# A change to a kernel

A Trainium2 kernel in raw Bass. Each change is traced through the code before it is run; then its result is given, and at the end why.

## The inputs

From the reference program:

~~~python
kernel_name = 'mk_adaln_ffn_d1_seqx_r8_603a12'
~~~

The reference program's inputs, by name, type and shape:

~~~text
x: float32 [128, 32, 512]
cond_128: float32 [128, 128]
L0_cond_W0: float32 [128, 128]
L0_cond_b0: float32 [128]
L0_cond_W1: float32 [128, 128]
L0_cond_b1: float32 [128]
L0_cond_W2: float32 [128, 8]
L0_cond_b2: float32 [8]
L0_cond_weight: float32 [8, 32, 32, 1]
L0_cond_bias_k: float32 [8, 32]
L0_ffn_w_gate: float32 [1376, 512]
L0_ffn_w_up: float32 [1376, 512]
L0_ffn_w_down: float32 [512, 1376]
~~~

## The kernel

This version passes the check below.

~~~python
import concourse.bass as bass
from concourse import mybir
from contextlib import ExitStack
P = 128
GROUP = 32
B, C, D = 128, 32, 512
BT = P // C
TILES = B // BT
K = 8
F = 1376
FG = 44
FP = FG * GROUP
SLICES = [16, 16, 12]
OFF = [0, 512, 1024]
DG = D // GROUP
DC = D // P
FC = FP // P
ROWS = (F + P - 1) // P
LAST = F - (ROWS - 1) * P
EXP16 = 0x7F80
MIN16 = 27 << 7
BIAS16 = 7 << 7
QMAX = 240.0
def adaln_mx_ffn(nc, x, cond, W0, b0, W1, b1, W2, b2, cw, cb, wg, wu, wd, out):
    f32, bf16, f8 = mybir.dt.float32, mybir.dt.bfloat16, mybir.dt.float8e4
    i32, i16 = mybir.dt.int32, mybir.dt.int16
    ALU, ACT, AX = mybir.AluOpType, mybir.ActivationFunctionType, mybir.AxisListType
    x_rows = x.rearrange("(t b) c d -> (b c) t d", b=BT)
    out_rows = out.rearrange("(t b) c d -> (b c) t d", b=BT)
    with ExitStack() as ctx:
        def sb(name, shape, dt):
            return ctx.enter_context(nc.sbuf_tensor(name, shape, dt))
        def pb(name, shape, dt):
            return ctx.enter_context(nc.psum_tensor(name, shape, dt))
        def sem(name):
            return ctx.enter_context(nc.semaphore(name))
        X = sb("X", [P, TILES * D], f32)
        wgT = sb("wgT", [P, DC, FP], bf16)
        wuT = sb("wuT", [P, DC, FP], bf16)
        wdT = sb("wdT", [P, FC, D], bf16)
        RING = 4
        wnat = sb("wnat", [P, RING, 2, D], f32)
        dnat = sb("dnat", [P, DC, FP], f32)
        wq8 = sb("wq8", [P, FP], f8)
        wq16 = sb("wq16", [P, FP], bf16)
        wd16 = sb("wd16", [P, FP], bf16)
        wmax = sb("wmax", [P, FG], f32)
        wexp = sb("wexp", [P, FG], i16)
        wsc = sb("wsc", [P, 3, FG], bf16)
        winv = sb("winv", [P, FG], f32)
        identf = sb("identf", [P, P], f32)
        ident = sb("ident", [P, P], bf16)
        bdmask = sb("bdmask", [P, BT, C], f32)
        pick_t = sb("pick_t", [P, TILES], f32)
        pick_b = sb("pick_b", [P, BT], f32)
        condn = sb("condn", [P, P], f32)
        condT = sb("condT", [P, P], f32)
        w0s = sb("w0s", [P, P], f32)
        w1s = sb("w1s", [P, P], f32)
        w2s = sb("w2s", [P, K], f32)
        b0c = sb("b0c", [P, 1], f32)
        b1c = sb("b1c", [P, 1], f32)
        b2r = sb("b2r", [P, K], f32)
        h0T = sb("h0T", [P, P], f32)
        h1T = sb("h1T", [P, P], f32)
        logit = sb("logit", [P, K], f32)
        lmax = sb("lmax", [P, 1], f32)
        eatt = sb("eatt", [P, K], f32)
        esum = sb("esum", [P, 1], f32)
        erec = sb("erec", [P, 1], f32)
        att = sb("att", [P, K], f32)
        attm = sb("attm", [P, BT, K], f32)
        attR = sb("attR", [BT * K, TILES], f32)
        cwbd = sb("cwbd", [BT * K, C, P], f32)
        cbbd = sb("cbbd", [BT * K, P], f32)
        aggT = sb("aggT", [P, TILES, C], f32)
        abias = sb("abias", [P, TILES], f32)
        bd = sb("bd", [P, BT, C], f32)
        c32 = sb("c32", [P, D], f32)
        xmax = sb("xmax", [P, DG], f32)
        xexp = sb("xexp", [P, DG], i16)
        xsc = sb("xsc", [P, DG], bf16)
        xinv = sb("xinv", [P, DG], f32)
        xq8 = sb("xq8", [P, D], f8)
        xq16 = sb("xq16", [P, D], bf16)
        xd16 = sb("xd16", [P, D], bf16)
        xT = sb("xT", [P, 2, DC, P], bf16)
        h32 = sb("h32", [P, 2, FP], f32)
        hmax = sb("hmax", [P, FG], f32)
        hexp = sb("hexp", [P, FG], i16)
        hsc = sb("hsc", [P, 2, FG], bf16)
        hinv = sb("hinv", [P, FG], f32)
        hq8 = sb("hq8", [P, FP], f8)
        hq16 = sb("hq16", [P, FP], bf16)
        hd16 = sb("hd16", [P, FP], bf16)
        hT = sb("hT", [P, FC, P], bf16)
        yo = sb("yo", [P, 2, D], f32)
        G = [pb(f"G{n}", [P, 512], f32) for n in range(2)]
        U = [pb(f"U{n}", [P, 512], f32) for n in range(2)]
        Y = pb("Y", [P, 512], f32)
        CP = pb("CP", [P, 512], f32)
        TA = pb("TA", [P, 1024], bf16)
        TB = pb("TB", [P, 1024], bf16)
        GB, YB = G[0][:, :].bitcast(bf16), Y[:, :].bitcast(bf16)
        AGG = 6
        x_first, x_rest = sem("x_first"), sem("x_rest")
        cond_in, cwb_in, mlp_in = sem("cond_in"), sem("cwb_in"), sem("mlp_in")
        w_in = [sem(f"w_in{n}") for n in range(RING)]
        d_in = [sem(f"d_in{n}") for n in range(4)]
        pool_c = sem("pool_c")
        logit_r, pad_r = sem("logit_r"), sem("pad_r")
        dve_c = sem("dve_c")
        act_c = sem("act_c")
        pe_c = sem("pe_c")
        wmax_r, wexp_r, wsc_r, winv_r = sem("wmax_r"), sem("wexp_r"), sem("wsc_r"), sem("winv_r")
        wa_r, wconv_r, wclamp_r, wq_r, wt_r, wt_out = (sem(n) for n in (
            "wa_r", "wconv_r", "wclamp_r", "wq_r", "wt_r", "wt_out"))
        gu_r = sem("gu_r")
        silu_r = sem("silu_r")
        mul_r = sem("mul_r")
        hmax_r = sem("hmax_r")
        hexp_r, hsc_r, hinv_r = sem("hexp_r"), sem("hsc_r"), sem("hinv_r")
        ha_r = sem("ha_r")
        hconv_r, hclamp_r = sem("hconv_r"), sem("hclamp_r")
        hq_r = sem("hq_r")
        ht_r = sem("ht_r")
        ht_out = sem("ht_out")
        y_r, yo_r = sem("y_r"), sem("yo_r")
        bd_r, c_r, c_out = sem("bd_r"), sem("c_r"), sem("c_out")
        xmax_r, xexp_r, xsc_r, xinv_r = sem("xmax_r"), sem("xexp_r"), sem("xsc_r"), sem("xinv_r")
        xa_r, xconv_r, xclamp_r, xq_r = sem("xa_r"), sem("xconv_r"), sem("xclamp_r"), sem("xq_r")
        xt_r, xt_out = sem("xt_r"), sem("xt_out")
        hclamp_go, xclamp_go, hconv_go, xconv_go = (sem(n) for n in (
            "hclamp_go", "xclamp_go", "hconv_go", "xconv_go"))
        stored = [sem(f"stored{n}") for n in range(2)]
        block = ctx.enter_context(nc.Block())
        def gj(ap, g):
            return ap.rearrange("p (g j) -> p g j", g=g)
        def jg(ap, g):
            return ap.rearrange("p (j g) -> p g j", g=g)
        def per_group(ap, g):
            return ap.unsqueeze(2).broadcast_to([P, g, GROUP])
        def wide(ap):
            return ap[:, 0:1024].rearrange("p (s j g) -> p s j g", s=2, g=16)
        def wide_scale(ap):
            return ap[:, 0:32].rearrange("p (s g) -> p s g", s=2).unsqueeze(2).broadcast_to([P, 2, GROUP, 16])
        def tail(ap):
            return ap[:, 1024:FP].rearrange("p (j g) -> p j g", g=12)
        def tail_scale(ap):
            return ap[:, 32:FG].unsqueeze(1).broadcast_to([P, GROUP, 12])
        def wide_groups(ap):
            return ap[:, 0:1024].rearrange("p (s j g) -> p s g j", s=2, g=16)
        def wide_natural(ap):
            return ap[:, 0:1024].rearrange("p (s g j) -> p s g j", s=2, g=16)
        def upper(ap):
            return ap.bitcast(i16).rearrange("p (n two) -> p n two", two=2)[:, :, 1]
        def pairs(n):
            return n + max(0, n - ROWS)
        def blocks(n):
            return 2 * min(n, ROWS) + 3 * max(0, n - ROWS)
        class At:
            def __init__(self, base, reg=None):
                self.base, self.reg, self.par = base, reg, base % 2
            def lin(self, k, c):
                v = k * self.base + c
                return v if self.reg is None else self.reg * (2 * k) + v
            def has(self, d):
                return self.reg is not None or 0 <= self.base + d < TILES
        def wait(eng, s, at, k, c):
            if at.reg is not None or k * at.base + c > 0:
                eng.wait_ge(s, at.lin(k, c))
        def pass_waits(eng, s):
            eng.sem_inc(s, 1)
        def prologue(weights, events, step):
            events["mlp"]()
            for n in range(ROWS + 6):
                weights(n)
                for name, after in (("logits", 1), ("softmax", 2), ("spread", 3), ("aggregate", 9)):
                    if n == after:
                        events[name]()
                for i, after in ((-3, 9), (-2, 10), (-1, 11), (0, 12), (1, 14), (2, 16)):
                    if n == after:
                        step(At(i))
        nothing = {name: lambda: None for name in ("mlp", "logits", "softmax", "spread", "aggregate")}
        def run(eng, step):
            step(At(3))
            with eng.Fori(0, (TILES - 8) // 2) as r:
                for u in range(2):
                    step(At(4 + u, r))
            for i in range(TILES - 4, TILES + 3):
                step(At(i))
        def scales(dve, mx, ex, sc, inv, mx_r, mx_n, ex_r, sc_r, inv_r, used_r, used_n, at, k):
            def exponent():
                wait(dve, mx_r, at, *mx_n)
                dve.tensor_scalar(ex, upper(mx), EXP16, None, ALU.bitwise_and).then_inc(ex_r, 1)
            def scale():
                wait(dve, ex_r, at, 1, k)
                dve.tensor_scalar(sc.bitcast(i16), ex, float(MIN16), float(-BIAS16), ALU.max, ALU.add).then_inc(sc_r, 1)
            def inverse():
                wait(dve, sc_r, at, 1, k)
                wait(dve, used_r, at, *used_n)
                dve.tensor_scalar(inv.bitcast(i32), sc.bitcast(i16), -65536.0, float(254 << 23),
                                  ALU.mult, ALU.add).then_inc(inv_r, 1)
            return exponent, scale, inverse
        @block.sync
        def _(sp):
            def load_rows(r):
                n = P if r < ROWS - 1 else LAST
                if r >= RING:
                    sp.wait_ge(wclamp_r, r - RING + 1)
                for m, w in enumerate((wg, wu)):
                    sp.dma_start(wnat[0:n, r % RING, m, :], w[r * P:r * P + n, :]).then_inc(w_in[r % RING], 16)
            for r in range(RING):
                load_rows(r)
            sp.dma_start(X[:, 0:4 * D].rearrange("p (t d) -> p t d", d=D), x_rows[:, 0:4, :]).then_inc(x_first, 16)
            for r in range(RING, ROWS):
                load_rows(r)
            sp.wait_ge(pool_c, 3)
            for n in range(DC):
                sp.dma_start(dnat[:, n, 0:F], wd[n * P:(n + 1) * P, :]).then_inc(d_in[n], 16)
            for n in range(4, TILES, 4):
                sp.dma_start(X[:, n * D:(n + 4) * D].rearrange("p (t d) -> p t d", d=D),
                             x_rows[:, n:n + 4, :]).then_inc(x_rest, 16)
            def step(at):
                if at.has(-3):
                    wait(sp, yo_r, at, 1, -2)
                    slot = (at.par + 1) % 2
                    sp.dma_start(out_rows[:, bass.ds(at.lin(1, -3), 1), :],
                                 yo[:, slot:slot + 1, :]).then_inc(stored[slot], 16)
            prologue(lambda n: None, nothing, step)
            run(sp, step)
            for n in range(2):
                sp.wait_ge(stored[n], 16 * (TILES // 2 + 1))
        @block.gpsimd
        def _(pool):
            pool.memset(dnat[:, :, F:FP], 0.0).then_inc(pool_c, 1)
            pool.memset(identf[:, :], 0.0).then_inc(pool_c, 1)
            pool.memset(ident[:, :], 0.0).then_inc(pool_c, 1)
            pool.wait_ge(pool_c, 3)
            pool.affine_select(out=identf[:, :], in_=identf[:, :], compare_op=ALU.not_equal, fill=1.0,
                               base=0, pattern=[[-1, P]], channel_multiplier=1).then_inc(pool_c, 1)
            pool.affine_select(out=ident[:, :], in_=ident[:, :], compare_op=ALU.not_equal, fill=1.0,
                               base=0, pattern=[[-1, P]], channel_multiplier=1).then_inc(pool_c, 1)
            pool.memset(cwbd[:, :, :], 0.0).then_inc(pool_c, 1)
            pool.memset(cbbd[:, :], 0.0).then_inc(pool_c, 1)
            pool.memset(bdmask[:, :, :], 0.0).then_inc(pool_c, 1)
            pool.wait_ge(pool_c, 8)
            for bl in range(BT):
                pool.memset(bdmask[C * bl:C * bl + C, bl, :], 1.0).then_inc(pool_c, 1)
                pool.wait_ge(pool_c, 9 + bl)
            def weights(n):
                if n >= ROWS + 4:
                    return
                pool.wait_ge(winv_r, n + 1)
                if n < ROWS:
                    v, g = wnat[:, n % RING, :, :].rearrange("p m (g j) -> p (m g) j", j=GROUP), 2 * DG
                else:
                    v, g = gj(dnat[:, n - ROWS, :], FG), FG
                pool.tensor_tensor(v, v, per_group(winv[:, 0:g], g), ALU.mult).then_inc(wa_r, 1)
            def step(at):
                if at.has(-1):
                    wait(pool, hinv_r, at, 1, 0)
                    h = h32[:, (at.par + 1) % 2, :]
                    pool.tensor_tensor(wide(h), wide(h), wide_scale(hinv[:, :]), ALU.mult).then_inc(ha_r, 1)
                    pool.tensor_tensor(tail(h), tail(h), tail_scale(hinv[:, :]), ALU.mult).then_inc(ha_r, 1)
                if at.has(2):
                    wait(pool, xinv_r, at, 1, 3)
                    v = gj(c32[:, :], DG)
                    pool.tensor_tensor(v, v, per_group(xinv[:, :], DG), ALU.mult).then_inc(xa_r, 1)
                if at.has(3):
                    if at.base == -3:
                        pool.wait_ge(dve_c, 12)
                        pool.wait_ge(pool_c, 12)
                    wait(pool, c_r, at, 1, 3)
                    pool.tensor_tensor(bd[:, :, :], aggT[:, bass.ds(at.lin(1, 3), 1), :].broadcast_to([P, BT, C]),
                                       bdmask[:, :, :], ALU.mult).then_inc(bd_r, 1)
            prologue(weights, nothing, step)
            run(pool, step)
        @block.scalar
        def _(act):
            act.dma_start(condn[:, :], cond).then_inc(cond_in, 16)
            act.dma_start(w0s[:, :], W0).then_inc(mlp_in, 16)
            act.dma_start(b0c[:, :], b0.rearrange("(p a) -> p a", a=1)).then_inc(mlp_in, 16)
            act.dma_start(w1s[:, :], W1).then_inc(mlp_in, 16)
            act.dma_start(b1c[:, :], b1.rearrange("(p a) -> p a", a=1)).then_inc(mlp_in, 16)
            act.dma_start(w2s[:, :], W2).then_inc(mlp_in, 16)
            act.dma_start(b2r[:, :], b2.rearrange("(a k) -> a k", a=1).broadcast_to([P, K])).then_inc(mlp_in, 16)
            def mlp():
                act.wait_ge(mlp_in, 96)
                act.wait_ge(pe_c, 2)
                act.activation(h0T[:, :], Y[:, 0:P], ACT.Gelu, bias=b0c[:, 0:1]).then_inc(act_c, 1)
                act.wait_ge(pe_c, 3)
                act.activation(h1T[:, :], Y[:, 0:P], ACT.Gelu, bias=b1c[:, 0:1]).then_inc(act_c, 1)
                act.wait_ge(pool_c, 7)
                for bl in range(BT):
                    act.dma_start(cwbd[K * bl:K * bl + K, :, C * bl:C * bl + C], cw).then_inc(cwb_in, 16)
                    act.dma_start(cbbd[K * bl:K * bl + K, C * bl:C * bl + C], cb).then_inc(cwb_in, 16)
            def logits():
                act.wait_ge(dve_c, 5)
                act.activation(eatt[:, :], logit[:, :], ACT.Exp, accum_out=esum[:, 0:1]).then_inc(act_c, 1)
            def weights(n):
                if 1 <= n < ROWS + 5:
                    width = 2 * D if n - 1 < ROWS else FP
                    act.wait_ge(wclamp_r, pairs(n))
                    if n > 1:
                        act.wait_ge(wq_r, pairs(n - 1))
                    act.activation(wq16[:, 0:width], wq8[:, 0:width], ACT.Copy).then_inc(wconv_r, 1)
                if n >= 2:
                    rows_out(n - 2) if n - 2 < ROWS else down_out(n - 2 - ROWS)
            def rows_out(r):
                s = min(r // 4, 2)
                g, g0 = SLICES[s], 4 * r - OFF[s] // GROUP
                for m, (bank, wT) in enumerate(((TA, wgT), (GB, wuT))):
                    act.wait_ge(wt_r, 2 * r + m + 1)
                    dst = wT[:, :, OFF[s]:OFF[s] + g * GROUP].rearrange("p k (j g) -> p k g j", g=g)
                    act.activation(dst[:, :, g0:g0 + 4, :],
                                   bank[:, 0:DC * P].rearrange("p (k g j) -> p k g j", k=DC, g=4),
                                   ACT.Copy).then_inc(wt_out, 1)
            def down_out(n):
                for s in range(3):
                    w = 2 * ROWS + 3 * n + s
                    act.wait_ge(wt_r, w + 1)
                    nb = SLICES[s] // 4
                    bank = (TA, YB)[w % 2]
                    act.activation(wdT[:, 4 * s:4 * s + nb, n * P:(n + 1) * P],
                                   bank[:, 0:nb * P].rearrange("p (c n) -> p c n", n=P), ACT.Copy).then_inc(wt_out, 1)
            def silu(at, s):
                wait(act, gu_r, at, 3, s + 1)
                wait(act, hclamp_r, at, 1, -1)
                o, w = OFF[s], SLICES[s] * GROUP
                act.activation(h32[:, at.par, o:o + w], G[(at.par + s) % 2][:, 0:w], ACT.Silu).then_inc(silu_r, 1)
            def rows_t(at, s):
                wait(act, ht_r, at, 3, s - 5)
                if s == 0:
                    wait(act, y_r, at, 1, -2)
                nb = SLICES[s] // 4
                act.activation(hT[:, 4 * s:4 * s + nb, :],
                               (TA, TB, TA)[s][:, 0:nb * P].rearrange("p (c n) -> p c n", n=P),
                               ACT.Copy).then_inc(ht_out, 1)
            def step(at):
                if at.has(0):
                    silu(at, 0)
                if at.has(-2):
                    rows_t(at, 0)
                    rows_t(at, 1)
                if at.has(0):
                    silu(at, 1)
                if at.has(-2):
                    rows_t(at, 2)
                if at.has(1):
                    wait(act, xt_r, at, 1, 2)
                    wait(act, gu_r, at, 3, 0)
                    act.activation(xT[:, (at.par + 1) % 2, :, :],
                                   TB[:, 0:DC * P].rearrange("p (c n) -> p c n", n=P), ACT.Copy).then_inc(xt_out, 1)
                if at.has(0):
                    silu(at, 2)
                if at.has(-1):
                    wait(act, hclamp_r, at, 1, 0)
                    wait(act, hq_r, at, 2, -2)
                    pass_waits(act, hconv_go)
                    act.activation(hq16[:, :], hq8[:, :], ACT.Copy).then_inc(hconv_r, 1)
                if at.has(3):
                    if at.base == -3:
                        act.wait_ge(dve_c, 12)
                    wait(act, c_r, at, 1, 4)
                    wait(act, xclamp_r, at, 1, 3)
                    act.activation(c32[:, :], CP[:, :], ACT.Identity,
                                   bias=abias[:, bass.ds(at.lin(1, 3), 1)]).then_inc(c_out, 1)
                if at.has(2):
                    wait(act, xclamp_r, at, 1, 3)
                    wait(act, xq_r, at, 1, 2)
                    pass_waits(act, xconv_go)
                    act.activation(xq16[:, :], xq8[:, :], ACT.Copy).then_inc(xconv_r, 1)
            prologue(weights, {**nothing, "mlp": mlp, "logits": logits}, step)
            run(act, step)
        @block.vector
        def _(dve):
            for n in range(2):
                dve.sem_inc(stored[n], 16)
            dve.wait_ge(pool_c, 5)
            ib = identf[:, :].rearrange("p (t b) -> p t b", b=BT)
            dve.tensor_reduce(pick_t[:, :], ib, AX.X, ALU.add).then_inc(dve_c, 1)
            dve.tensor_reduce(pick_b[:, :], ib.rearrange("p t b -> p b t"), AX.X, ALU.add).then_inc(dve_c, 1)
            def mlp():
                dve.wait_ge(pe_c, 1)
                dve.tensor_copy(condT[:, :], Y[:, 0:P]).then_inc(dve_c, 1)
            def logits():
                dve.wait_ge(pe_c, 4)
                dve.wait_ge(mlp_in, 96)
                dve.tensor_tensor(logit[:, :], Y[:, 0:K], b2r[:, :], ALU.add).then_inc(logit_r, 1)
                dve.wait_ge(logit_r, 1)
                dve.tensor_reduce(lmax[:, :], logit[:, :], AX.X, ALU.max).then_inc(dve_c, 1)
                dve.wait_ge(dve_c, 4)
                dve.tensor_scalar(logit[:, :], logit[:, :], lmax[:, 0:1], None, ALU.subtract).then_inc(dve_c, 1)
            def softmax():
                dve.wait_ge(act_c, 3)
                dve.reciprocal(erec[:, :], esum[:, :]).then_inc(dve_c, 1)
                dve.wait_ge(dve_c, 6)
                dve.tensor_scalar(att[:, :], eatt[:, :], erec[:, 0:1], None, ALU.mult).then_inc(dve_c, 1)
                dve.wait_ge(dve_c, 7)
                dve.tensor_tensor(attm[:, :, :], att[:, :].unsqueeze(1).broadcast_to([P, BT, K]),
                                  pick_b[:, :].unsqueeze(2).broadcast_to([P, BT, K]), ALU.mult).then_inc(dve_c, 1)
            def spread():
                dve.wait_ge(pe_c, 5)
                dve.tensor_copy(attR[:, :], Y[0:BT * K, 0:TILES]).then_inc(dve_c, 1)
            def aggregate():
                dve.wait_ge(pe_c, 6)
                dve.tensor_copy(aggT[:, :, 0:16].rearrange("p t o -> p o t"),
                                U[0][:, :].rearrange("p (o t) -> p o t", t=TILES)).then_inc(dve_c, 1)
                dve.tensor_copy(aggT[:, :, 16:32].rearrange("p t o -> p o t"),
                                U[1][:, :].rearrange("p (o t) -> p o t", t=TILES)).then_inc(dve_c, 1)
                dve.tensor_copy(abias[:, :], Y[:, 0:TILES]).then_inc(dve_c, 1)
            def pad_rows():
                slot = (ROWS - 1) % RING
                dve.wait_ge(wclamp_r, ROWS - RING)
                dve.memset(wnat[LAST:P, slot, :, :], 0.0).then_inc(pad_r, 1)
                dve.wait_ge(pad_r, 1)
            def tile_scales(n):
                down = n - ROWS
                g = 2 * DG if down < 0 else FG
                if down < 0:
                    if n == ROWS - 1:
                        pad_rows()
                    dve.wait_ge(w_in[n % RING], 32 * (n // RING + 1))
                    src = wnat[:, n % RING, :, :].rearrange("p m (g j) -> p (m g) j", j=GROUP)
                else:
                    dve.wait_ge(d_in[down], 16)
                    src = gj(dnat[:, down, :], FG)
                dve.tensor_reduce(wmax[:, 0:g], src, AX.X, ALU.max, apply_absolute_value=True).then_inc(wmax_r, 1)
                return scales(dve, wmax[:, 0:g], wexp[:, 0:g], wsc[:, n % 3, 0:g], winv[:, 0:g], wmax_r, (1, 1),
                              wexp_r, wsc_r, winv_r, wa_r, (1, 0), At(n), 1)
            def round8(n):
                dve.wait_ge(wa_r, n + 1)
                if n:
                    dve.wait_ge(wconv_r, n)
                src = wnat[:, n % RING, :, :].rearrange("p m d -> p (m d)") if n < ROWS else dnat[:, n - ROWS, :]
                dve.tensor_scalar(wide_groups(wq8[:, :]), wide_natural(src), QMAX, -QMAX, ALU.min, ALU.max,
                                  saturate=False).then_inc(wclamp_r, 1)
                if n >= ROWS:
                    dve.tensor_scalar(jg(wq8[:, 1024:FP], 12), gj(src[:, 1024:FP], 12), QMAX, -QMAX, ALU.min, ALU.max,
                                      saturate=False).then_inc(wclamp_r, 1)
            def rescale(n):
                dve.wait_ge(wconv_r, n + 1)
                if n:
                    dve.wait_ge(wt_r, blocks(n))
                sc = wsc[:, n % 3, :]
                dve.tensor_tensor(wide(wd16[:, :]), wide(wq16[:, :]), wide_scale(sc), ALU.mult).then_inc(wq_r, 1)
                if n >= ROWS:
                    dve.tensor_tensor(tail(wd16[:, :]), tail(wq16[:, :]), tail_scale(sc), ALU.mult).then_inc(wq_r, 1)
            def weights(n):
                steps = tile_scales(n) if n < ROWS + 4 else ()
                for k, part in enumerate(steps):
                    part()
                    if k == 0 and n >= 2:
                        rescale(n - 2)
                if n >= ROWS + 4:
                    rescale(n - 2)
                if 1 <= n < ROWS + 5:
                    round8(n - 1)
            def mul(at, s):
                wait(dve, silu_r, at, 3, s + 1)
                o, w = OFF[s], SLICES[s] * GROUP
                dve.tensor_tensor(h32[:, at.par, o:o + w], h32[:, at.par, o:o + w], U[(at.par + s) % 2][:, 0:w],
                                  ALU.mult).then_inc(mul_r, 1)
            def step(at):
                h = h32[:, at.par, :]
                if at.has(-3):
                    wait(dve, y_r, at, 1, -2)
                    slot = (at.par + 1) % 2
                    n = 16 * ((at.base - 3) // 2 + 1)
                    dve.wait_ge(stored[slot], n if at.reg is None else at.reg * 16 + n)
                    dve.tensor_tensor(yo[:, slot, :], X[:, bass.ds(at.lin(D, -3 * D), D)], Y[:, :],
                                      ALU.add).then_inc(yo_r, 1)
                if at.has(1):
                    wait(dve, xconv_r, at, 1, 2)
                    wait(dve, xt_r, at, 1, 1)
                    dve.tensor_tensor(xd16[:, :].rearrange("p (j g) -> p j g", g=DG),
                                      xq16[:, :].rearrange("p (j g) -> p j g", g=DG),
                                      xsc[:, :].unsqueeze(1).broadcast_to([P, GROUP, DG]), ALU.mult).then_inc(xq_r, 1)
                if at.has(2):
                    wait(dve, c_out, at, 1, 3)
                    dve.tensor_reduce(xmax[:, :], gj(c32[:, :], DG), AX.X, ALU.max,
                                      apply_absolute_value=True).then_inc(xmax_r, 1)
                if at.has(0):
                    mul(at, 0)
                if at.has(2):
                    for part in scales(dve, xmax[:, :], xexp[:, :], xsc[:, :], xinv[:, :], xmax_r, (1, 3),
                                       xexp_r, xsc_r, xinv_r, xa_r, (1, 2), at, 3):
                        part()
                if at.has(0):
                    mul(at, 1)
                if at.has(-1):
                    wait(dve, ha_r, at, 2, 0)
                    wait(dve, hconv_r, at, 1, -1)
                    pass_waits(dve, hclamp_go)
                    dve.tensor_scalar(hq8[:, :], h32[:, (at.par + 1) % 2, :], QMAX, -QMAX, ALU.min, ALU.max,
                                      saturate=False).then_inc(hclamp_r, 1)
                if at.has(0):
                    wait(dve, mul_r, at, 3, 2)
                    dve.tensor_reduce(hmax[:, 0:32].rearrange("p (s g) -> p s g", s=2), wide_groups(h),
                                      AX.X, ALU.max, apply_absolute_value=True).then_inc(hmax_r, 1)
                    mul(at, 2)
                if at.has(2):
                    wait(dve, xa_r, at, 1, 3)
                    wait(dve, xconv_r, at, 1, 2)
                    pass_waits(dve, xclamp_go)
                    dve.tensor_scalar(jg(xq8[:, :], DG), gj(c32[:, :], DG), QMAX, -QMAX, ALU.min, ALU.max,
                                      saturate=False).then_inc(xclamp_r, 1)
                if at.has(0):
                    wait(dve, mul_r, at, 3, 3)
                    dve.tensor_reduce(hmax[:, 32:FG], jg(h[:, 1024:FP], 12), AX.X, ALU.max,
                                      apply_absolute_value=True).then_inc(hmax_r, 1)
                if at.has(0):
                    for part in scales(dve, hmax[:, :], hexp[:, :], hsc[:, at.par, :], hinv[:, :], hmax_r, (2, 2),
                                       hexp_r, hsc_r, hinv_r, ha_r, (2, 0), at, 1):
                        part()
                if at.has(-1):
                    wait(dve, hconv_r, at, 1, 0)
                    wait(dve, ht_r, at, 3, -3)
                    sc = hsc[:, (at.par + 1) % 2, :]
                    dve.tensor_tensor(wide(hd16[:, :]), wide(hq16[:, :]), wide_scale(sc), ALU.mult).then_inc(hq_r, 1)
                    dve.tensor_tensor(tail(hd16[:, :]), tail(hq16[:, :]), tail_scale(sc), ALU.mult).then_inc(hq_r, 1)
            prologue(weights, {"mlp": mlp, "logits": logits, "softmax": softmax, "spread": spread,
                               "aggregate": aggregate}, step)
            run(dve, step)
        @block.tensor
        def _(pe):
            def mlp():
                pe.wait_ge(cond_in, 16)
                pe.wait_ge(pool_c, 5)
                pe.matmul(Y[:, 0:P], condn[:, :], identf[:, :], start=True, stop=True).then_inc(pe_c, 1)
                pe.wait_ge(dve_c, 3)
                pe.wait_ge(mlp_in, 96)
                pe.matmul(Y[:, 0:P], w0s[:, :], condT[:, :], start=True, stop=True).then_inc(pe_c, 1)
                pe.wait_ge(act_c, 1)
                pe.matmul(Y[:, 0:P], w1s[:, :], h0T[:, :], start=True, stop=True).then_inc(pe_c, 1)
                pe.wait_ge(act_c, 2)
                pe.matmul(Y[:, 0:K], h1T[:, :], w2s[:, :], start=True, stop=True).then_inc(pe_c, 1)
            def softmax():
                pe.wait_ge(dve_c, 8)
                pe.matmul(Y[0:BT * K, 0:TILES], attm[:, :, :].rearrange("p b k -> p (b k)"), pick_t[:, :],
                          start=True, stop=True).then_inc(pe_c, 1)
            def spread():
                pe.wait_ge(dve_c, 9)
                pe.wait_ge(cwb_in, 16 * 2 * BT)
                pe.matmul(Y[:, 0:TILES], cbbd[:, :], attR[:, :], start=True, stop=True)
            def weights(n):
                if n >= 2:
                    transposes(n - 2)
                if 4 <= n < 4 + AGG:
                    for o in range((n - 4) * C // AGG, (n - 3) * C // AGG):
                        last = pe.matmul(U[o // 16][:, (o % 16) * TILES:(o % 16 + 1) * TILES], cwbd[:, o, :],
                                         attR[:, :], start=True, stop=True)
                    if n == 3 + AGG:
                        last.then_inc(pe_c, 1)
            def transposes(n):
                pe.wait_ge(wq_r, pairs(n + 1))
                if n < ROWS:
                    for m, bank in enumerate((TA, GB)):
                        if n:
                            pe.wait_ge(wt_out, 2 * n - 1 + m)
                        for k in range(DC):
                            last = pe.transpose(bank[:, k * P:(k + 1) * P], wd16[:, m * D + k * P:m * D + (k + 1) * P],
                                                ident[:, :])
                        last.then_inc(wt_r, 1)
                else:
                    if n == ROWS:
                        pe.wait_ge(dve_c, 12)
                    for s in range(3):
                        w = 2 * ROWS + 3 * (n - ROWS) + s
                        pe.wait_ge(wt_out, w - 1)
                        for k in range(SLICES[s] // 4):
                            o = OFF[s] + k * P
                            last = pe.transpose((TA, YB)[w % 2][:, k * P:(k + 1) * P], wd16[:, o:o + P], ident[:, :])
                        last.then_inc(wt_r, 1)
            def gate_up(at, s):
                wait(pe, mul_r, at, 3, s - 1)
                if s == 0:
                    wait(pe, xt_out, at, 1, 1)
                w = SLICES[s] * GROUP
                slot = (at.par + s) % 2
                for k in range(DC):
                    for bank, wT in ((G[slot], wgT), (U[slot], wuT)):
                        last = pe.matmul(bank[:, 0:w], xT[:, at.par, k, :], wT[:, k, OFF[s]:OFF[s] + w],
                                         start=(k == 0), stop=(k == DC - 1))
                last.then_inc(gu_r, 1)
            def turn(at, s):
                if s == 0:
                    wait(pe, hq_r, at, 2, -2)
                    wait(pe, ht_out, at, 3, -6)
                elif s == 1 and at.has(0):
                    wait(pe, xt_out, at, 1, 1)
                elif s == 1:
                    wait(pe, ht_out, at, 3, -7)
                else:
                    wait(pe, ht_out, at, 3, -5)
                for k in range(SLICES[s] // 4):
                    o = OFF[s] + k * P
                    last = pe.transpose((TA, TB, TA)[s][:, k * P:(k + 1) * P], hd16[:, o:o + P], ident[:, :])
                last.then_inc(ht_r, 1)
            def down(at, s):
                wait(pe, ht_out, at, 3, s - 5)
                if s == 0:
                    wait(pe, yo_r, at, 1, -2)
                for k in range(SLICES[s] // 4):
                    c = 4 * s + k
                    last = pe.matmul(Y[:, :], hT[:, c, :], wdT[:, c, :], start=(c == 0), stop=(c == FC - 1))
                if s == 2:
                    last.then_inc(y_r, 1)
            def step(at):
                if at.base == 0:
                    pe.wait_ge(wt_out, blocks(ROWS))
                if at.base == 2:
                    pe.wait_ge(wt_out, blocks(ROWS + 4))
                if at.has(0):
                    gate_up(at, 0)
                if at.has(-2):
                    turn(at, 0)
                    turn(at, 1)
                if at.has(0):
                    gate_up(at, 1)
                if at.has(-2):
                    down(at, 0)
                    turn(at, 2)
                if at.has(1):
                    wait(pe, xq_r, at, 1, 2)
                    if at.has(-2):
                        wait(pe, ht_out, at, 3, -4)
                    for k in range(DC):
                        last = pe.transpose(TB[:, k * P:(k + 1) * P], xd16[:, k * P:(k + 1) * P], ident[:, :])
                    last.then_inc(xt_r, 1)
                if at.has(0):
                    gate_up(at, 2)
                if at.has(3):
                    if at.base == -3:
                        pe.wait_ge(x_first, 16)
                    if at.base == 1:
                        pe.wait_ge(x_rest, 16 * (TILES // 4 - 1))
                    wait(pe, bd_r, at, 1, 4)
                    wait(pe, c_out, at, 1, 3)
                    pe.matmul(CP[:, :], bd[:, :, :].rearrange("p b o -> p (b o)"), X[:, bass.ds(at.lin(D, 3 * D), D)],
                              start=True, stop=True).then_inc(c_r, 1)
                if at.has(-2):
                    down(at, 1)
                    down(at, 2)
            prologue(weights, {**nothing, "mlp": mlp, "softmax": softmax, "spread": spread}, step)
            run(pe, step)
_INS = ['x', 'cond_128', 'L0_cond_W0', 'L0_cond_b0', 'L0_cond_W1', 'L0_cond_b1', 'L0_cond_W2', 'L0_cond_b2',
        'L0_cond_weight', 'L0_cond_bias_k', 'L0_ffn_w_gate', 'L0_ffn_w_up', 'L0_ffn_w_down']
_OUTS = [((128, 32, 512), 'float32')]
def kernel(**inputs):
    import numpy as _np
    import concourse.bacc as _bacc
    from concourse import mybir as _mybir
    from concourse.bass_utils import run_bass_kernel_spmd as _run
    nc = _bacc.Bacc("TRN2", target_bir_lowering=False, num_devices=1)
    arrays, args = {}, []
    for name in _INS:
        a = _np.ascontiguousarray(inputs[name])
        if name == 'L0_cond_weight':
            a = a.reshape(a.shape[:3])
        arrays[f"in_{name}_dram"] = a
        args.append(nc.dram_tensor(f"in_{name}_dram", a.shape, _mybir.dt.from_np(a.dtype), kind="ExternalInput").ap())
    for i, (shape, dtype) in enumerate(_OUTS):
        dt = _mybir.dt.from_np(_np.dtype(dtype))
        args.append(nc.dram_tensor(f"out_{i}_dram", shape, dt, kind="ExternalOutput").ap())
    adaln_mx_ffn(nc, *args)
    r = _run(nc, [arrays], core_ids=[0])
    return r.results[0]["out_0_dram"]
~~~

## The check

Each version is built for the chip and then run in the instruction-level simulator with its race detector on. The run must end, and the outputs must be finite and agree with the reference within bounds. A version can fail by a data race, a semaphore race, a deadlock, NaN or inf, wrong values, a read of memory that it has not written, or a refusal by the build. The simulator fills memory that was never written with NaN and refuses most reads of bytes that still belong to an earlier tile.

## Change 1, to the kernel above

~~~diff
--- before.py
+++ after.py
@@ -102,9 +102,10 @@
         TA = pb("TA", [P, 1024], bf16)
         TB = pb("TB", [P, 1024], bf16)
         GB, YB = G[0][:, :].bitcast(bf16), Y[:, :].bitcast(bf16)
-        AGG = 6
+        AGG, AGG_AT = 4, 5
         x_first, x_rest = sem("x_first"), sem("x_rest")
-        cond_in, cwb_in, mlp_in = sem("cond_in"), sem("cwb_in"), sem("mlp_in")
+        cond_in, cwb_in = sem("cond_in"), sem("cwb_in")
+        mlp_in = [sem(f"mlp_in{n}") for n in range(3)]
         w_in = [sem(f"w_in{n}") for n in range(RING)]
         d_in = [sem(f"d_in{n}") for n in range(4)]
         pool_c = sem("pool_c")
@@ -171,16 +172,19 @@
                 eng.wait_ge(s, at.lin(k, c))
         def pass_waits(eng, s):
             eng.sem_inc(s, 1)
-        def prologue(weights, events, step):
+        START = (0, 1, 2, "logits", 3, "softmax", 4, "spread", 5, 6, 7, 8, "aggregate", 9, At(-3), 10, At(-2),
+                 11, At(-1), 12)
+        ORDER = START + (At(0), 13, At(1), 14, 15, 16, At(2))
+        AHEAD = START + (13, At(0), 14, At(1), 15, 16, At(2))
+        def prologue(weights, events, step, order):
             events["mlp"]()
-            for n in range(ROWS + 6):
-                weights(n)
-                for name, after in (("logits", 1), ("softmax", 2), ("spread", 3), ("aggregate", 9)):
-                    if n == after:
-                        events[name]()
-                for i, after in ((-3, 9), (-2, 10), (-1, 11), (0, 12), (1, 14), (2, 16)):
-                    if n == after:
-                        step(At(i))
+            for item in order:
+                if isinstance(item, str):
+                    events[item]()
+                elif isinstance(item, int):
+                    weights(item)
+                else:
+                    step(item)
         nothing = {name: lambda: None for name in ("mlp", "logits", "softmax", "spread", "aggregate")}
         def run(eng, step):
             step(At(3))
@@ -227,7 +231,7 @@
                     slot = (at.par + 1) % 2
                     sp.dma_start(out_rows[:, bass.ds(at.lin(1, -3), 1), :],
                                  yo[:, slot:slot + 1, :]).then_inc(stored[slot], 16)
-            prologue(lambda n: None, nothing, step)
+            prologue(lambda n: None, nothing, step, ORDER)
             run(sp, step)
             for n in range(2):
                 sp.wait_ge(stored[n], 16 * (TILES // 2 + 1))
@@ -251,6 +255,10 @@
             def weights(n):
                 if n >= ROWS + 4:
                     return
+                if n == ROWS - 2:
+                    pool.wait_ge(wclamp_r, ROWS - RING)
+                    pool.wait_ge(wa_r, n)
+                    pool.memset(wnat[LAST:P, (ROWS - 1) % RING, :, :], 0.0).then_inc(pad_r, 1)
                 pool.wait_ge(winv_r, n + 1)
                 if n < ROWS:
                     v, g = wnat[:, n % RING, :, :].rearrange("p m (g j) -> p (m g) j", j=GROUP), 2 * DG
@@ -274,19 +282,18 @@
                     wait(pool, c_r, at, 1, 3)
                     pool.tensor_tensor(bd[:, :, :], aggT[:, bass.ds(at.lin(1, 3), 1), :].broadcast_to([P, BT, C]),
                                        bdmask[:, :, :], ALU.mult).then_inc(bd_r, 1)
-            prologue(weights, nothing, step)
+            prologue(weights, nothing, step, AHEAD)
             run(pool, step)
         @block.scalar
         def _(act):
             act.dma_start(condn[:, :], cond).then_inc(cond_in, 16)
-            act.dma_start(w0s[:, :], W0).then_inc(mlp_in, 16)
-            act.dma_start(b0c[:, :], b0.rearrange("(p a) -> p a", a=1)).then_inc(mlp_in, 16)
-            act.dma_start(w1s[:, :], W1).then_inc(mlp_in, 16)
-            act.dma_start(b1c[:, :], b1.rearrange("(p a) -> p a", a=1)).then_inc(mlp_in, 16)
-            act.dma_start(w2s[:, :], W2).then_inc(mlp_in, 16)
-            act.dma_start(b2r[:, :], b2.rearrange("(a k) -> a k", a=1).broadcast_to([P, K])).then_inc(mlp_in, 16)
+            act.dma_start(w0s[:, :], W0).then_inc(mlp_in[0], 16)
+            act.dma_start(b0c[:, :], b0.rearrange("(p a) -> p a", a=1)).then_inc(mlp_in[0], 16)
+            act.dma_start(w1s[:, :], W1).then_inc(mlp_in[1], 16)
+            act.dma_start(b1c[:, :], b1.rearrange("(p a) -> p a", a=1)).then_inc(mlp_in[1], 16)
+            act.dma_start(w2s[:, :], W2).then_inc(mlp_in[2], 16)
+            act.dma_start(b2r[:, :], b2.rearrange("(a k) -> a k", a=1).broadcast_to([P, K])).then_inc(mlp_in[2], 16)
             def mlp():
-                act.wait_ge(mlp_in, 96)
                 act.wait_ge(pe_c, 2)
                 act.activation(h0T[:, :], Y[:, 0:P], ACT.Gelu, bias=b0c[:, 0:1]).then_inc(act_c, 1)
                 act.wait_ge(pe_c, 3)
@@ -371,7 +378,7 @@
                     wait(act, xq_r, at, 1, 2)
                     pass_waits(act, xconv_go)
                     act.activation(xq16[:, :], xq8[:, :], ACT.Copy).then_inc(xconv_r, 1)
-            prologue(weights, {**nothing, "mlp": mlp, "logits": logits}, step)
+            prologue(weights, {**nothing, "mlp": mlp, "logits": logits}, step, ORDER)
             run(act, step)
         @block.vector
         def _(dve):
@@ -386,7 +393,7 @@
                 dve.tensor_copy(condT[:, :], Y[:, 0:P]).then_inc(dve_c, 1)
             def logits():
                 dve.wait_ge(pe_c, 4)
-                dve.wait_ge(mlp_in, 96)
+                dve.wait_ge(mlp_in[2], 32)
                 dve.tensor_tensor(logit[:, :], Y[:, 0:K], b2r[:, :], ALU.add).then_inc(logit_r, 1)
                 dve.wait_ge(logit_r, 1)
                 dve.tensor_reduce(lmax[:, :], logit[:, :], AX.X, ALU.max).then_inc(dve_c, 1)
@@ -410,17 +417,12 @@
                 dve.tensor_copy(aggT[:, :, 16:32].rearrange("p t o -> p o t"),
                                 U[1][:, :].rearrange("p (o t) -> p o t", t=TILES)).then_inc(dve_c, 1)
                 dve.tensor_copy(abias[:, :], Y[:, 0:TILES]).then_inc(dve_c, 1)
-            def pad_rows():
-                slot = (ROWS - 1) % RING
-                dve.wait_ge(wclamp_r, ROWS - RING)
-                dve.memset(wnat[LAST:P, slot, :, :], 0.0).then_inc(pad_r, 1)
-                dve.wait_ge(pad_r, 1)
             def tile_scales(n):
                 down = n - ROWS
                 g = 2 * DG if down < 0 else FG
                 if down < 0:
                     if n == ROWS - 1:
-                        pad_rows()
+                        dve.wait_ge(pad_r, 1)
                     dve.wait_ge(w_in[n % RING], 32 * (n // RING + 1))
                     src = wnat[:, n % RING, :, :].rearrange("p m (g j) -> p (m g) j", j=GROUP)
                 else:
@@ -521,7 +523,7 @@
                     dve.tensor_tensor(wide(hd16[:, :]), wide(hq16[:, :]), wide_scale(sc), ALU.mult).then_inc(hq_r, 1)
                     dve.tensor_tensor(tail(hd16[:, :]), tail(hq16[:, :]), tail_scale(sc), ALU.mult).then_inc(hq_r, 1)
             prologue(weights, {"mlp": mlp, "logits": logits, "softmax": softmax, "spread": spread,
-                               "aggregate": aggregate}, step)
+                               "aggregate": aggregate}, step, AHEAD)
             run(dve, step)
         @block.tensor
         def _(pe):
@@ -530,11 +532,13 @@
                 pe.wait_ge(pool_c, 5)
                 pe.matmul(Y[:, 0:P], condn[:, :], identf[:, :], start=True, stop=True).then_inc(pe_c, 1)
                 pe.wait_ge(dve_c, 3)
-                pe.wait_ge(mlp_in, 96)
+                pe.wait_ge(mlp_in[0], 32)
                 pe.matmul(Y[:, 0:P], w0s[:, :], condT[:, :], start=True, stop=True).then_inc(pe_c, 1)
                 pe.wait_ge(act_c, 1)
+                pe.wait_ge(mlp_in[1], 32)
                 pe.matmul(Y[:, 0:P], w1s[:, :], h0T[:, :], start=True, stop=True).then_inc(pe_c, 1)
                 pe.wait_ge(act_c, 2)
+                pe.wait_ge(mlp_in[2], 32)
                 pe.matmul(Y[:, 0:K], h1T[:, :], w2s[:, :], start=True, stop=True).then_inc(pe_c, 1)
             def softmax():
                 pe.wait_ge(dve_c, 8)
@@ -545,14 +549,14 @@
                 pe.wait_ge(cwb_in, 16 * 2 * BT)
                 pe.matmul(Y[:, 0:TILES], cbbd[:, :], attR[:, :], start=True, stop=True)
             def weights(n):
+                if AGG_AT <= n < AGG_AT + AGG:
+                    for o in range((n - AGG_AT) * C // AGG, (n + 1 - AGG_AT) * C // AGG):
+                        last = pe.matmul(U[o // 16][:, (o % 16) * TILES:(o % 16 + 1) * TILES], cwbd[:, o, :],
+                                         attR[:, :], start=True, stop=True)
+                    if n == AGG_AT + AGG - 1:
+                        last.then_inc(pe_c, 1)
                 if n >= 2:
                     transposes(n - 2)
-                if 4 <= n < 4 + AGG:
-                    for o in range((n - 4) * C // AGG, (n - 3) * C // AGG):
-                        last = pe.matmul(U[o // 16][:, (o % 16) * TILES:(o % 16 + 1) * TILES], cwbd[:, o, :],
-                                         attR[:, :], start=True, stop=True)
-                    if n == 3 + AGG:
-                        last.then_inc(pe_c, 1)
             def transposes(n):
                 pe.wait_ge(wq_r, pairs(n + 1))
                 if n < ROWS:
@@ -643,7 +647,7 @@
                 if at.has(-2):
                     down(at, 1)
                     down(at, 2)
-            prologue(weights, {**nothing, "mlp": mlp, "softmax": softmax, "spread": spread}, step)
+            prologue(weights, {**nothing, "mlp": mlp, "softmax": softmax, "spread": spread}, step, ORDER)
             run(pe, step)
 _INS = ['x', 'cond_128', 'L0_cond_W0', 'L0_cond_b0', 'L0_cond_W1', 'L0_cond_b1', 'L0_cond_W2', 'L0_cond_b2',
         'L0_cond_weight', 'L0_cond_bias_k', 'L0_ffn_w_gate', 'L0_ffn_w_up', 'L0_ffn_w_down']
~~~

### Trace

1. Hunks in order.
- `AGG, AGG_AT = 4, 5`; `mlp_in` split into three semaphores.
- Prologue becomes lists: `ORDER` (SP, ACT, PE) and `AHEAD` (POOL, DVE), which differ after item 12. "logits", "softmax" and "spread" move one later; "aggregate" follows 8.
- POOL: memset of `wnat[96:128, 2]` inside `weights(9)`, incrementing `pad_r`.
- ACT: DMAs paired on `mlp_in[0..2]`; `wait_ge(mlp_in, 96)` removed.
- DVE: logits waits `mlp_in[2]`; `pad_rows` replaced by `wait_ge(pad_r, 1)`.
- PE: three `mlp_in` waits; U matmuls at n=5..8, ahead of `transposes`.

Constants: ROWS=11, LAST=96, TILES=32. `blocks(11)=22`, `blocks(15)=34`. At(1) now precedes 14 in ORDER.

2. Are the MLP loads still ordered? Each semaphore gets two DMAs, and 32 needs both in full. ACT reads `b0c` after `pe_c>=2`, which the matmul behind `mlp_in[0]>=32` raises. `b1c` follows `pe_c>=3`, behind `mlp_in[1]>=32`. `b2r` has DVE's own wait. All four weights and biases on this path are covered.

3. Is the pad memset ordered against other users of slot 2? Slot 2 holds rows 2, 6, 10. `wclamp_r>=7` means `round8(6)` has read it. DVE issues that in `weights(7)`, well before POOL's `weights(9)`. `wa_r>=9` covers POOL's own multiply on row 6. The DMA for r=10 writes partitions 0:96 only, disjoint from 96:128. DVE's reduce for n=10 waits `pad_r`, and POOL's multiply follows `winv_r>=11`. DVE's `weights(10)` comes after At(-3), where DVE does nothing, so no cycle forms. The operand is SBUF, start partition 96, legal for GpSimd.

4. Do the events and U matmuls line up? o ranges: 0–7, 8–15, 16–23, 24–31; n=8 raises `pe_c` to 6. PE "spread" after 4 waits `dve_c>=9`, from DVE "spread" after its 4, which waits `pe_c>=5` from PE "softmax" after 3. PE `weights(5)` follows, so `attR` and `cwbd` are ready. DVE "aggregate" after its `weights(8)` needs PE at n=8. PE must first finish `transposes(5)`, needing `wq_r>=6` from DVE `weights(7)`. DVE `rescale(6)` waits `wt_r>=12`, given by `transposes(5)`. The Trainium skill, "TensorE: Matmul & The Clock Gate", states that matmuls complete in program order, so `pe_c=6` also covers the bias matmul into Y.

5. Does the new order deadlock at items 12–16?
- PE: 12 gives `wt_r=22`. At(0) needs `wt_out>=22` (ACT 12), `xt_out>=1` (ACT At(-1)), `bd_r>=4`.
- POOL reaches At(0) only after 13, which needs `winv_r>=14`, from DVE 13.
- DVE 13 needs `wa_r>=13` (POOL 12), `wconv_r>=12` (ACT 12), `wt_r>=22`. All come before PE At(0). DVE 13 gives `wq_r=13`, `wclamp_r=15`.
- ACT At(0) ends by waiting `xclamp_r>=3` from DVE At(0), which needs `xa_r>=3` from POOL At(0). Reachable.
- ACT 13 needs `wclamp_r>=pairs(13)=15`, `wq_r>=13`, then PE 13 needs `wq_r>=13`. Met.
- DVE 14: `rescale(12)` waits `wconv_r>=13` (ACT 13) and `wt_r>=25` (PE 13). Both sit before At(1) in ORDER.
- PE At(1): `gate_up(1,0)` waits `mul_r>=2`, `xt_out>=2`, from At(0). `gate_up(1,1)` waits `mul_r>=3`. The transpose waits `xq_r>=3` from DVE At(1), after DVE 14, reachable as above.
- DVE 15: `rescale(13)` waits `wt_r>=28` (PE 14) and `wconv_r>=14` (ACT 14), after At(1) on each engine. ACT At(1) needs `hclamp_r>=1`, `xclamp_r>=4` from DVE At(1), which precedes DVE 15.
No cycle appears.

6. PSUM banks of the weight transposes against the steps. TA/GB carry rows; TA/YB carry down blocks. `GB` is G[0]. PE At(0) writes G[0] after `wt_out>=22`, so all GB copies are done. For n=11: w=22 TA, 23 YB, 24 TA, each behind `wt_out>=w-1`. YB's first write follows `dve_c>=12`, after `abias` was copied. At(2) waits `wt_out>=34` before TA and Y are used. TB is touched only by steps. At(1) moved before 14 uses G, U, TB, CP only, which leaves TA and YB alone.

7. U banks: `gate_up(0,0)` overwrites U after aggregate's reads? PE At(-3) waits `bd_r>=1`, and POOL produced it behind `dve_c>=12`. Ordered.

8. Does the ACT order protect `wq16` and `wq8` under AHEAD? ACT n writes `wq16` behind `wq_r>=pairs(n-1)`: n=14 gives 15, so `rescale(12)` is done in both parts. `round8(n)` waits `wconv_r>=n`: `round8(13)` in DVE 14 needs 13, ACT 13's copy of tile 12. These are counted waits, independent of the placement of steps.

9. Y during the events. Y writes: logits matmul (`pe_c=4`), then the softmax matmul behind `dve_c>=8`, after DVE read Y in logits (`logit_r` chain on DVE). The bias matmul is behind `dve_c>=9`. The `dve_c` count order on DVE is unchanged: 3 after mlp, 5 logits, 8 softmax, 9 spread, 12 aggregate. ACT logits after its item 2: ACT 2 needs `wt_r>=2`, PE 2, which follows PE mlp and needs `wq_r>=1` from DVE 2, before DVE logits. ACT's wait `dve_c>=5` is met by DVE logits after its 2. DVE 3 needs `wconv_r>=2` (ACT 2). DVE softmax needs `act_c>=3`, met. PE 3 needs `wq_r>=2` (DVE 3) and `wt_out>=1,2` (ACT 2).

10. Neighbours of the new POOL memset. Its predecessor is the multiply on row 8 (after "aggregate", empty for POOL), completed by `wa_r>=9`. Its successor multiplies slot 1, a different range from slot 2. Is the memset ordered after the DMA that wrote row 6 into partitions 96:128? That DMA precedes DVE's `w_in[2]>=64` wait, which precedes `round8(6)`, so `wclamp_r>=7` covers it. The threshold is unambiguous: `wclamp_r` has one incrementer, DVE, in queue order.

11. Removed waits. `pad_rows` lost DVE's `wclamp_r>=7`, now held by POOL. ACT's lost `mlp_in>=96` is covered in step 2; ACT's later DMAs into `cwbd` still wait `pool_c>=7`. With the memset gone from DVE, the reduce for n=10 writing `wmax` follows the earlier exponent read through the `wexp_r` wait of n=9. Arithmetic is unchanged, and the lists contain items 0–16 and At(-3)..At(2) once each.

12. Step data under the shifted At(0)/At(1). Step semaphores use their own counts. DVE At(1) writes `xd16` behind `xt_r>=2`, and POOL's `bd` write waits `c_r`. `hsc`, `h32`, `c32` are not shared with the weight path. PE At(1) waits `x_rest>=112`, and SP issues those loads after row 10's load, which needs only `wclamp_r>=7`.

13. Weighing. No deadlock cycle, no unordered access and no illegal operand were found. The riskiest new access is POOL's memset of `wnat[96:128, 2]`, closed by `pool.wait_ge(wclamp_r, ROWS - RING)`, `pool.wait_ge(wa_r, n)` and `dve.wait_ge(pad_r, 1)`. Next is the AHEAD/ORDER split, which step 5 shows acyclic. The forecast is a pass.

Verdict before the run: it passes the check (chance of passing: 85 in 100).

### Result

The version failed with a data race.

~~~text
RaceCondition: Serialization hazard (Pool instruction with Q7 core 0 writing SBUF partitions 96-111 then Pool instruction with Q7 core 6 writing SBUF partitions 96-111): the earlier instruction is Pool instruction #27 and engine Pool is only synchronized with Pool instructions through #26 when the current instruction issues; two Q7 cores both reading, or both writing, the same 16 SBUF partitions at the same time can corrupt data and hang the Pool engine (seen on trn2 hardware). Make the Pool engine wait for the earlier instruction's completion before it issues the current one.
Earlier instruction:
I-183 :  PL Memset wait:S[wa_r]>=9 out=[dt.float32@wnat_set+395264:[[4096, 32], [1, 1024]]] mode=Const constant=0  update:S[pad_r]++1
Current instruction:
I-185 :  PL TensorTensor wait:S[winv_r]>=10 out=[dt.float32@wnat_set+1024:[[4096, 128], [1, 1024]]] in=[dt.float32@wnat_set+1024:[[4096, 128], [1, 1024]], dt.float32@winv_set:[[44, 128], [1, 32], [0, 32]]] op=AluOpType.mult  update:S[wa_r]++1
~~~

## Trying a fix

The message pairs change 1's memset of `wnat[LAST:P, (ROWS - 1) % RING, :, :]` in POOL `weights(9)` (`wait:S[wa_r]>=9`, incrementing `pad_r`) with the multiply after it on slot 1 (`wait:S[winv_r]>=10`). Step 10 called them safe because the bytes differ. Q7 cores are counted from an operand's start partition: the memset starts at 96, so core 0 writes 96-111; the multiply starts at 0, so core 6 writes them. `winv_r>=10` proves only DVE's inverse for row 9; DVE waits for `pad_r` one row later. POOL must therefore itself wait for `pad_r>=1` before the multiply. Directly after the memset the wait closes every later Pool instruction too; before it, `wa_r>=9` suffices. The `bdmask` memsets already have such waits.

~~~diff
--- before.py
+++ after.py
@@ -260,4 +260,5 @@
                     pool.wait_ge(wa_r, n)
                     pool.memset(wnat[LAST:P, (ROWS - 1) % RING, :, :], 0.0).then_inc(pad_r, 1)
+                    pool.wait_ge(pad_r, 1)
                 pool.wait_ge(winv_r, n + 1)
                 if n < ROWS:
~~~

POOL now issues row 9's multiply only after the memset has completed, so cores 0 and 6 cannot meet on partitions 96-111. `pad_r` has one increment, from the memset itself, and DVE still waits for the same count of 1; the memset needs only `wclamp_r>=7` and `wa_r>=9`, so no cycle arises. The remaining risk is a fault in the reordered `AHEAD` and `ORDER` lists that this early stop hid; their dependencies recount without a cycle. Chance of passing: 90 in 100.

The patched version passed the check.

The run confirms that the added `pool.wait_ge(pad_r, 1)` removes the reported hazard and that this build and these inputs show no second fault; the patched version was not run on a chip. The patch cures the fault and keeps the memset on POOL. It gives up only the overlap of that memset with row 9's multiply.

## Why change 1 failed

The deciding rule is that two Q7 cores must not both read, or both write, the same 16 SBUF partitions at once, as the message states; here both write. The Trainium skill, "GPSIMD Engine Reference", adds that consecutive Pool instructions are no barrier between cores. Before the change this memset ran on DVE. On trn2 such an overlap has been seen to corrupt data and hang the engine; whether the cores meet depends on timing.

The trace in hindsight. Step 10 reached the pair and closed it wrongly: "Its successor multiplies slot 1, a different range from slot 2." It never asked whether the successor's wait on `winv_r` implies completion of the memset.

The printed code held a pointer. The kernel's only other Pool writes to a range that does not start at partition 0, `pool.memset(bdmask[C * bl:C * bl + C, bl, :], 1.0)` for `bl` of 1 to 3, also write disjoint bytes, yet each is followed by `pool.wait_ge(pool_c, 9 + bl)`. The removed `pad_rows` likewise waited for `pad_r` on the engine that issued the memset, a wait that step 11 did not list as lost from the issuing engine.

Step 13 named the memset as riskiest, but its three closing waits leave the Pool successor out. Step 10 also misplaces row 8: its multiply precedes "aggregate". Step 2 counts four weights and biases where the code loads six, though all six are ordered. The deadlock counts of step 5 recount correctly.

To carry over. When a change puts a compute instruction on GpSimd, compare the start partitions of its operands with those of the Pool instructions before and after it. Where two different cores would both read, or both write, the same 16 partitions, check that Pool waits for the earlier instruction's completion before it issues the later one, even where the bytes differ. A wait by another engine's consumer orders the Pool successor only if Pool in turn waits for something that follows that wait.
